# A change to a kernel

A Trainium2 kernel in raw Bass. Each change is traced through the code before it is run; then its result is given, and at the end why.

## The inputs

The reference program's inputs, by name, type and shape:

~~~text
x: float32 [4, 512, 128]
ctx_1024: float32 [4, 32, 128]
L0_attn_Wq: float32 [128, 128]
L0_attn_Wk: float32 [128, 128]
L0_attn_Wv: float32 [128, 128]
L0_attn_Wo: float32 [128, 128]
L0_attn_bo: float32 [128]
L0_xattn_Wq: float32 [128, 1024]
L0_xattn_bq: float32 [1024]
L0_xattn_Wk: float32 [128, 1024]
L0_xattn_bk: float32 [1024]
L0_xattn_Wv: float32 [128, 1024]
L0_xattn_bv: float32 [1024]
L0_xattn_Wo: float32 [1024, 128]
L0_xattn_bo: float32 [128]
L0_ffn_router_w: float32 [128, 8]
L0_ffn_gate_proj: float32 [8, 128, 352]
L0_ffn_up_proj: float32 [8, 128, 352]
L0_ffn_down_proj: float32 [8, 352, 128]
~~~

## The kernel

This version passes the check below. Parts that the changes do not touch are left out, as marked.

~~~python
from contextlib import ExitStack
import concourse.bass as bass
from concourse import mybir
F32 = mybir.dt.float32
BF16 = mybir.dt.bfloat16
F16 = mybir.dt.float16
I32 = mybir.dt.int32
ALU = mybir.AluOpType
ACT = mybir.ActivationFunctionType
AX = mybir.AxisListType
P = 128
B, T, D = 4, 512, 128
NTOK = B * T
NT = NTOK // P
TPB = T // P
H1, DH = 16, 8
H2, DX, M = 16, 64, 32
HM = H2 * M
BM = B * M
NPAIR = H2 // 2
KT4 = HM // P
E, F = 8, 352
NF = -(-F // P)
FP = NF * P
TOPK = 2
NPK = TOPK * NT
NSLOT = TOPK * NTOK // P + E - 1
UNR = 3
NIT = NSLOT // UNR
EPS_Z = 1e-6
EPS_LN = 1e-5
BIG = 1e30
assert NIT * UNR == NSLOT
C_ID = 0
C_TRI = C_ID + P
C_BLK = C_TRI + P
C_SEG = C_BLK + P
C_REV = C_SEG + P
C_IOTA = C_REV + P
C_ONES = C_IOTA + P
C_J128 = C_ONES + P
C_TOK = C_J128 + NSLOT
C_DUMMY = C_TOK + NPK
C_HALF = C_DUMMY + NSLOT
C_EPS = C_HALF + 16
C_NEG = C_EPS + 1
NCONST = C_NEG + 1
VWT_BANK = (1, 2, 4, 5)
VW_BANK = (6, 7, 1, 2)
B_ID, B_STRICT, B_ONE, B_MASK = 0, P, 2 * P, 3 * P
NCONSTB = B_MASK + HM
SEMS = """ld_x0 ld_x1 ld_wqkv ld_wo1 ld_router ld_const ld_tables ld_constb ld_ctx ld_wk ld_wv ld_wq ld_bias ld_wo2 ld_gu ld_dn ld_bo1
 kt_ps vt_ps kt_sb vt_sb g_ps g_sb c_ps c_hi c_r1 c_mid c_r2 c_split csT_ps csT_sb crow_zero crow_ld
 vwt_ps vwt_sb vw_ps vw_sb xb_ready
 qkv_ps er_ready v_ready feat kc_ready kq_ready den_ready z_ready kv_ready u0_ps u1_ps qu_ready intra_ready
 s_ps sblk_ready qt_ps qt_sb inter_ps comb_ready out_ready outT_ps oT_sb wo_ps y1_ready st1_ready var1_ready
 ve1_ready rs1_ready nb1_ready x1_ready x1t_ps x1t_sb sc_ps max_ready sd_ready exp_ready sum_ready rsm_ready pn_ready
 pt_ps pt_sb pv_ps y2_ready st2_ready var2_ready ve2_ready rs2_ready nb2_ready x2_ready x2_ld x2t_ps x2t_sb rt_ps
 logits_ready route e2_ready onehot_ready rank_ps rowsel_ready slot_ps src_ready texp_ready dst_ready gathered xgt_ps xgt_sb
 wb_ready gate_ps up_ps silu_ready a_ready down_ps y_ready z_first z_sum z_st dl_ready z_var z_ve z_rs z_nb zn_ready zn_last out_st""".split()
def decoder_layer(nc, xn, xT, wqkv, wo1, bo1, consts, constb, ctxT, wk, wv, wqT, biases, wo2, router,
                  wgu, wdn, out):
    x2_dram = nc.dram_tensor("x2_rows", (NTOK, D), F32, kind="Internal").ap()
    y_dram = nc.dram_tensor("expert_rows", (TOPK * NTOK + NSLOT * P, D), F32, kind="Internal").ap()
    with ExitStack() as ctx:
        def sb(name, shape, dt=F32):
            return ctx.enter_context(nc.sbuf_tensor(name, shape, dt))
        S = {n: ctx.enter_context(nc.semaphore(n)) for n in SEMS}
        xt_loaded = [ctx.enter_context(nc.semaphore(f"xt_loaded{c}")) for c in range(TPB)]
        x2_stored = [ctx.enter_context(nc.semaphore(f"x2_stored{c}")) for c in range(TPB)]
        y_ld = [ctx.enter_context(nc.semaphore(f"y_ld{g}")) for g in range(4)]
        xg_loaded = [ctx.enter_context(nc.semaphore(f"xg_loaded{c}")) for c in range(UNR)]
        y_scattered = [ctx.enter_context(nc.semaphore(f"y_scattered{c}")) for c in range(UNR)]
        c32 = sb("c32", [P, NCONST])
        cb = sb("cb", [P, NCONSTB], BF16)
        wqkv_sb = sb("wqkv_sb", [P, 3 * D])
        wo1_sb = sb("wo1_sb", [P, D])
        bo1_sb = sb("bo1_sb", [P, D])
        router_sb = sb("router_sb", [P, E])
        wgu_sb = sb("wgu_sb", [P, E * 2 * FP])
        wdn_sb = sb("wdn_sb", [P, E * NF * D])
        ident, tri = c32[:, C_ID:C_ID + P], c32[:, C_TRI:C_TRI + P]
        blockmask, segment = c32[:, C_BLK:C_BLK + P], c32[:, C_SEG:C_SEG + P]
        identb, strictb, onesb = cb[:, B_ID:B_ID + P], cb[:, B_STRICT:B_STRICT + P], cb[:, B_ONE:B_ONE + P]
        causalb = cb[:, B_MASK:B_MASK + HM]
        ctx_sb = sb("ctx_sb", [P, BM])
        early = sb("early", [P, 8 * H2 * DX])
        part = lambda k, n=1: early[:, k * H2 * DX:(k + n) * H2 * DX]
        wk_sb, wv_sb = part(0), part(1)
        wq_sb = part(2).rearrange("p (q d) -> p q d", q=NPAIR)
        wo2_sb = part(3).rearrange("p (q d) -> p q d", q=NPAIR)
        kT = part(4).rearrange("p (q m) -> p q m", q=NPAIR)
        vT = part(5).rearrange("p (q m) -> p q m", q=NPAIR)
        vwT = part(6, 2).rearrange("p (b m) -> p b m", b=B)
        yk = part(0, 4).rearrange("p (k n d) -> p k n d", k=TOPK, d=D)
        z = part(4, 2).rearrange("p (n d) -> p n d", d=D)
        zn = part(6, 2).rearrange("p (n d) -> p n d", d=D)
        bias_sb = sb("bias_sb", [P, 2 * NPAIR + H2 + 1])
        G = sb("G", [P, B, HM])
        VW = sb("VW", [P, B, KT4 * D])
        c_r = sb("c_r", [P, 2, H2])
        c_parts = sb("c_parts", [P, 3, H2], BF16)
        c_partsT = sb("c_partsT", [H2, 3, BM], BF16)
        crow = sb("crow", [P, H2, BM], BF16)
        x_all = sb("x_all", [P, NT, D])
        xb_all = sb("xb_all", [P, NT, D])
        xT_sb = sb("xT_sb", [P, TPB, P])
        ex = sb("ex", [P, 2, 2 * D])
        rl = sb("rl", [P, 2, 2 * D])
        vn = sb("vn", [P, 2, D])
        qk = sb("qk", [P, 2, 2 * D])
        kcum = sb("kcum", [P, D])
        kcq = sb("kcq", [P, D + H1])
        den = sb("den", [P, H1])
        Z = sb("Z", [P, H1])
        kv = sb("kv", [P, 2, DH * D])
        qu = sb("qu", [P, DH * D])
        intra = sb("intra", [P, D])
        osum = sb("osum", [P, D])
        on_t = sb("on_t", [P, D])
        sblk = sb("sblk", [P, D])
        qT = sb("qT", [P, P])
        oT = sb("oT", [P, P])
        y1 = sb("y1", [P, 2, D])
        st = sb("st", [P, 2, 6])
        mv1 = sb("mv1", [P, 2, 2])
        ve = sb("ve", [P, 4])
        negm = sb("negm", [P, 4])
# ... lines 129 to 143 left out
        x2_all = sb("x2_all", [P, NT, D])
# ... lines 145 to 155 left out
        wtop = sb("wtop", [P, TOPK, NT])
# ... lines 157 to 167 left out
        endcmp = sb("endcmp", [P, NSLOT, E])
        texp = sb("texp", [P, NSLOT])
        texpi = sb("texpi", [P, NSLOT], I32)
        rowsel = sb("rowsel", [P, NPK, P], F16)
        tilesel = sb("tilesel", [P, NPK, NSLOT], F16)
        sv = sb("sv", [P, 4, NSLOT])
        src_row = sb("src_row", [P, NSLOT], I32)
        dst_row = sb("dst_row", [P, NSLOT], I32)
        xg = sb("xg", [P, UNR, D])
        xgT = sb("xgT", [P, UNR, P])
        wb = part(4, 4)[:, 0:UNR * 2 * FP].rearrange("p (u f) -> p u f", u=UNR)
        sg = sb("sg", [P, UNR, FP])
        aT = sb("aT", [P, UNR, FP])
        yx = sb("yx", [P, UNR, D])
        stz = sb("stz", [P, NT, 6])
        mvz = sb("mvz", [P, NT, 2])
        vez = sb("vez", [P, NT])
        rsz = sb("rsz", [P, NT])
        negz = sb("negz", [P, NT])
        nbz = sb("nbz", [P, NT])
        ps = [ctx.enter_context(nc.psum_tensor(f"bank{i}", [P, 512], F32)) for i in range(8)]
        block = ctx.enter_context(nc.Block())
        def tile_steps(eng, step, lag):
            for c in range(TPB):
                step(0, c)
            with eng.Fori(1, B) as b:
                for c in range(TPB):
                    step(b, c)
            for c in range(lag):
                step(B, c)
        def on(b, c, lag):
            return not isinstance(b, int) or 0 <= TPB * b + c - lag < NT
        def cnt_of(b, c, lag):
            return TPB * b + (c - lag + 1)
        def carries(b, c, lag):
            k = c - lag
            return 3 * (b + k // TPB) + k % TPB
        def wait(eng, sem, v):
            if not isinstance(v, int) or v > 0:
                eng.wait_ge(sem, v)
        @block.sync
        def _(sp):
            x_rows = xn.rearrange("(n p) d -> p n d", p=P)
            sp.dma_start(xT_sb[:, 0, :], xT[:, 0:P]).then_inc(xt_loaded[0], 16)
            sp.dma_start(wqkv_sb[:], wqkv).then_inc(S["ld_wqkv"], 16)
            sp.dma_start(ctx_sb[:], ctxT).then_inc(S["ld_ctx"], 16)
            sp.dma_start(wk_sb, wk).then_inc(S["ld_wk"], 16)
            sp.dma_start(c32[:, 0:C_REV], consts[:, 0:C_REV]).then_inc(S["ld_const"], 16)
            sp.dma_start(bias_sb[:], biases).then_inc(S["ld_bias"], 16)
            sp.dma_start(wv_sb, wv).then_inc(S["ld_wv"], 16)
            sp.dma_start(wq_sb, wqT).then_inc(S["ld_wq"], 16)
            sp.dma_start(cb[:], constb).then_inc(S["ld_constb"], 16)
            sp.dma_start(wo2_sb, wo2).then_inc(S["ld_wo2"], 16)
            sp.dma_start(xT_sb[:, 1, :], xT[:, P:2 * P]).then_inc(xt_loaded[1], 16)
            sp.dma_start(wo1_sb[:], wo1).then_inc(S["ld_wo1"], 16)
            sp.dma_start(bo1_sb[:], bo1.partition_broadcast(P)).then_inc(S["ld_bo1"], 16)
            sp.dma_start(x_all[:, 0:TPB, :], x_rows[:, 0:TPB, :]).then_inc(S["ld_x0"], 16)
            sp.dma_start(c32[:, C_REV:NCONST], consts[:, C_REV:NCONST]).then_inc(S["ld_tables"], 16)
            for c in range(2, TPB):
                sp.dma_start(xT_sb[:, c, :], xT[:, c * P:(c + 1) * P]).then_inc(xt_loaded[c], 16)
            sp.dma_start(router_sb[:], router).then_inc(S["ld_router"], 16)
            sp.dma_start(x_all[:, TPB:, :], x_rows[:, TPB:, :]).then_inc(S["ld_x1"], 16)
            sp.wait_ge(S["csT_sb"], 1)
            sp.wait_ge(S["crow_zero"], 1)
            for k in range(3):
                sp.dma_start(crow[k:k + 1], c_partsT[:, k, :]).then_inc(S["crow_ld"], 16)
            sp.dma_start(wgu_sb[:], wgu).then_inc(S["ld_gu"], 16)
            sp.dma_start(wdn_sb[:], wdn).then_inc(S["ld_dn"], 16)
            def step(b, c):
                if not isinstance(b, int) or b < B - 1:
                    sp.wait_ge(S["qkv_ps"], cnt_of(b, c, 0))
                    sp.dma_start(xT_sb[:, c, :], xT[:, bass.ds((b + 1) * T + c * P, P)]).then_inc(xt_loaded[c], 16)
                if on(b, c, 4):
                    sp.wait_ge(S["x2_ready"], cnt_of(b, c, 4))
                    sp.dma_start(x2_dram[bass.ds((b - 1) * T + c * P, P), :],
                                 x2_ring[:, c, :]).then_inc(x2_stored[c], 16)
            for c in range(TPB):
                step(0, c)
            with sp.Fori(1, B - 1) as b:
                for c in range(TPB):
                    step(b, c)
            for b in (B - 1, B):
                for c in range(TPB):
                    step(b, c)
            for c in range(TPB):
                sp.wait_ge(x2_stored[c], 16 * (B + 1))
            sp.dma_start(x2_all[:], x2_dram.rearrange("(n p) d -> p n d", p=P)).then_inc(S["x2_ld"], 16)
            for k in range(UNR):
                sp.wait_ge(y_scattered[k], 16 * NIT)
            yv = y_dram[0:TOPK * NTOK, :].rearrange("(k n p) d -> p k n d", p=P, k=TOPK)
            for g in range(4):
                for k in range(TOPK):
                    sp.dma_start(yk[:, k, 4 * g:4 * g + 4, :], yv[:, k, 4 * g:4 * g + 4, :]).then_inc(y_ld[g], 16)
            ov = out.rearrange("(n p) d -> p n d", p=P)
            for g in range(4):
                sp.wait_ge(S["zn_ready"], g + 1)
                if g == 3:
                    sp.wait_ge(S["zn_last"], 1)
                sp.dma_start(ov[:, 4 * g:4 * g + 4, :], zn[:, 4 * g:4 * g + 4, :]).then_inc(S["out_st"], 16)
            sp.wait_ge(S["out_st"], 64)
        @block.tensor
        def _(pe):
            mm = nc.tensor.matmul
            def context_products():
                pe.wait_ge(S["ld_ctx"], 16)
                for w, bank, loaded, done in ((wk_sb, 4, "ld_wk", "kt_ps"), (wv_sb, 6, "ld_wv", "vt_ps")):
                    pe.wait_ge(S[loaded], 16)
                    for q in range(NPAIR):
                        last = mm(ps[bank + q // 4][:, (q % 4) * BM:(q % 4 + 1) * BM], w[:, q * P:(q + 1) * P],
                                  ctx_sb[:], start=True, stop=True)
                    last.then_inc(S[done], 1)
                pe.wait_ge(S["kt_sb"], 1)
                for q in range(NPAIR):
                    last = mm(ps[3][:, 2 * q:2 * q + 2], kT[:, q, :],
                              bias_sb[:, 2 * NPAIR + 2 * q:2 * NPAIR + 2 * q + 2], start=True, stop=True)
                last.then_inc(S["c_ps"], 1)
                def head_products(h, bank, w, t, done):
                    r = slice(DX * (h // NPAIR), DX * (h // NPAIR) + DX)
                    last = mm(ps[bank][:, (h % 4) * BM:(h % 4 + 1) * BM], w[r, h % NPAIR, :], t[r, h % NPAIR, :],
                              start=True, stop=True)
                    if h % 4 == 3:
                        last.then_inc(S[done], 1)
# ... lines 290 to 314 left out
            def step(b, c):
# ... lines 316 to 320 left out
                if on(b, c, 0):
# ... lines 322 to 325 left out
                    pe.wait_ge(xt_loaded[c], 16 * (b + 1))
                    mm(ps[0][:, 0:3 * D], xT_sb[:, c, :], wqkv_sb[:], start=True, stop=True).then_inc(S["qkv_ps"], 1)
                if on(b, c, 2):
                    pe.wait_ge(S["x1_ready"], n(2))
                    wait(pe, S["logits_ready"], n(5))
                    nc.tensor.transpose(ps[4][:, 2 * P:3 * P], x1[:, (c - 2) % TPB, :], ident).then_inc(S["x1t_ps"], 1)
                if on(b, c, 3):
                    pe.wait_ge(S["pn_ready"], n(3))
# ... lines 334 to 351 left out
                if on(b, c, 1):
                    pe.wait_ge(S["out_ready"], n(1))
                    nc.tensor.transpose(ps[7][:, 0:P], on_t[:], ident).then_inc(S["outT_ps"], 1)
                if on(b, c, 3):
                    pe.wait_ge(S["pt_sb"], n(3))
# ... lines 357 to 362 left out
                if on(b, c, 4):
                    pe.wait_ge(S["x2_ready"], n(4))
                    if not on(b, c, 2):
                        wait(pe, S["logits_ready"], n(5))
                    nc.tensor.transpose(ps[4][:, 0:P], x2_ring[:, c, :], ident).then_inc(S["x2t_ps"], 1)
                if on(b, c, 1):
                    pe.wait_ge(S["oT_sb"], n(1))
                    mm(ps[7][:, P:P + D], oT[:], wo1_sb[:], start=True, stop=True).then_inc(S["wo_ps"], 1)
                if on(b, c, 0) and carried:
                    pe.wait_ge(S["feat"], n(0))
                    pe.wait_ge(S["v_ready"], n(0))
                    nc.tensor.transpose(ps[0][:, 0:P], qk[:, c % 2, 0:D], ident).then_inc(S["qt_ps"], 1)
                if on(b, c, 4):
                    pe.wait_ge(S["x2t_sb"], n(4))
                    mm(ps[4][:, P:P + E], x2T[:], router_sb[:], start=True, stop=True).then_inc(S["rt_ps"], 1)
                def running_sum(k):
                    mm(ps[1 + k][:], tri, kv[:, c % 2, k * 512:(k + 1) * 512], start=True,
                       stop=True).then_inc(S[f"u{k}_ps"], 1)
                if first_batch and c == 0:
                    context_products()
# ... lines 383 to 387 left out
                if on(b, c, 0) and carried:
                    pe.wait_ge(S["qt_sb"], carries(b, c, 0))
                    wait(pe, S["y1_ready"], n(1))
                    mm(ps[7][:, 2 * P:2 * P + D], qT[:], sblk[:], start=True, stop=True).then_inc(S["inter_ps"], 1)
                if on(b, c, 0) and c < TPB - 1:
                    if not carried:
                        wait(pe, S["sblk_ready"], carries(b, c, 0))
                    mm(ps[3][:, 0:D], qk[:, c % 2, D:2 * D], vn[:, c % 2, :], start=c == 0, stop=True,
                       skip_group_check=True).then_inc(S["s_ps"], 1)
                if first_batch and c == 3:
                    pe.wait_ge(S["ld_router"], 16)
# ... lines 399 to 401 left out
            mm(ps[0][:, 0:P], strictb, hb, start=True, stop=True)
            mm(ps[0][:, P:2 * P], onesb, hb, start=True, stop=True).then_inc(S["rank_ps"], 1)
            for i in range(NPK):
                if i % 8 == 0:
# ... lines 406 to 411 left out
            def estep(i, u):
                has = lambda lag: not isinstance(i, int) or 0 <= UNR * i + u - lag < NSLOT
                n = lambda lag: UNR * i + (u - lag + 1)
                sl = lambda lag: (u - lag) % UNR
                if has(1):
                    pe.wait_ge(S["wb_ready"], n(1))
                    pe.wait_ge(S["xgt_sb"], n(1))
                    wait(pe, S["silu_ready"], n(2))
                    for k in range(NF):
                        last = mm(ps[0][:, k * P:(k + 1) * P], wb[:, sl(1), k * P:(k + 1) * P], xgT[:, sl(1), :],
                                  start=True, stop=True)
                    last.then_inc(S["gate_ps"], 1)
                if has(0):
                    pe.wait_ge(xg_loaded[u], 16 * (i + 1))
                    wait(pe, S["xgt_sb"], n(1))
                    nc.tensor.transpose(ps[4][:, 0:P], xg[:, u, :], ident).then_inc(S["xgt_ps"], 1)
                if has(1):
                    wait(pe, S["a_ready"], n(2))
                    for k in range(NF):
                        last = mm(ps[1][:, k * P:(k + 1) * P], wb[:, sl(1), FP + k * P:FP + (k + 1) * P],
                                  xgT[:, sl(1), :], start=True, stop=True)
                    last.then_inc(S["up_ps"], 1)
                if has(2):
                    ed = pe.value_load(texpi[0:1, bass.ds(UNR * i + (u - 2), 1)], min_val=0, max_val=E - 1)
                    pe.wait_ge(S["a_ready"], n(2))
                    wait(pe, S["y_ready"], n(3))
                    for k in range(NF):
                        last = mm(ps[3][:, 0:D], aT[:, sl(2), k * P:(k + 1) * P],
                                  wdn_sb[:, bass.ds(ed * (NF * D) + k * D, D)], start=k == 0, stop=k == NF - 1)
                    last.then_inc(S["down_ps"], 1)
            for i in range(2):
                for u in range(UNR):
                    estep(i, u)
            with pe.Fori(2, NIT) as i:
                for u in range(UNR):
                    estep(i, u)
            for u in range(3):
                estep(NIT, u)
        @block.scalar
        def _(ac):
            act_f = nc.scalar.activation
            def context_copies():
                for g in range(4):
                    ac.wait_ge(S["g_ps"], g + 1)
                    act_f(G[:, :, g * P:(g + 1) * P].rearrange("p b (h m) -> p h b m", m=M),
                          ps[4 + g][:].rearrange("p (h b m) -> p h b m", b=B, m=M), ACT.Copy).then_inc(S["g_sb"], 1)
                ac.wait_ge(S["csT_ps"], 1)
                act_f(c_partsT[:].rearrange("p k m -> p (k m)"), ps[3].bitcast(BF16)[0:H2, 0:3 * BM],
                      ACT.Copy).then_inc(S["csT_sb"], 1)
                for b in range(B):
                    ac.wait_ge(S["vw_ps"], b + 1)
                    act_f(VW[:, b, :], ps[VW_BANK[b]][:], ACT.Copy).then_inc(S["vw_sb"], 1)
            def step(b, c):
                n = lambda lag: cnt_of(b, c, lag)
                if on(b, c, 0):
                    s2 = c % 2
                    ac.wait_ge(S["qkv_ps"], n(0))
                    act_f(ex[:, s2, :], ps[0][:, 0:2 * D], ACT.Exp)
                    act_f(rl[:, s2, :], ps[0][:, 0:2 * D], ACT.Relu).then_inc(S["er_ready"], 1)
                if on(b, c, 2):
                    ac.wait_ge(S["x1t_ps"], n(2))
                    act_f(x1T[:], ps[4][:, 2 * P:3 * P], ACT.Copy).then_inc(S["x1t_sb"], 1)
                if on(b, c, 0):
                    act_f(vn[:, c % 2, :], ps[0][:, 2 * D:3 * D], ACT.Copy).then_inc(S["v_ready"], 1)
                if on(b, c, 3):
                    ac.wait_ge(S["pt_ps"], n(3))
                    act_f(pT[:], ps[6][:], ACT.Copy).then_inc(S["pt_sb"], 1)
                if on(b, c, 4):
                    ac.wait_ge(S["nb2_ready"], n(4))
                    ac.wait_ge(x2_stored[c], 16 * b)
                    act_f(x2_ring[:, c, :], y2[:, c % 2, :], ACT.Identity, bias=nb2[:, c % 2:c % 2 + 1],
                          scale=rs2[:, c % 2:c % 2 + 1]).then_inc(S["x2_ready"], 1)
                if on(b, c, 1):
                    ac.wait_ge(S["outT_ps"], n(1))
                    act_f(oT[:], ps[7][:, 0:P], ACT.Copy).then_inc(S["oT_sb"], 1)
                if on(b, c, 4):
                    ac.wait_ge(S["x2t_ps"], n(4))
                    act_f(x2T[:], ps[4][:, 0:P], ACT.Copy).then_inc(S["x2t_sb"], 1)
                if on(b, c, 0) and c > 0:
                    ac.wait_ge(S["qt_ps"], carries(b, c, 0))
                    act_f(qT[:], ps[0][:, 0:P], ACT.Copy).then_inc(S["qt_sb"], 1)
                if on(b, c, 2):
                    ac.wait_ge(S["sd_ready"], n(2))
                    act_f(pr[:, c % 2, :], pr[:, c % 2, :], ACT.Exp, scale=float(DX) ** -0.5).then_inc(S["exp_ready"], 1)
                if on(b, c, 1):
                    s2 = (c - 1) % 2
                    ac.wait_ge(S["nb1_ready"], n(1))
                    act_f(x1[:, (c - 1) % TPB, :], y1[:, s2, :], ACT.Identity, bias=nb1[:, s2:s2 + 1],
                          scale=rs1[:, s2:s2 + 1]).then_inc(S["x1_ready"], 1)
                if isinstance(b, int) and b == 0 and c == 0:
                    context_copies()
            tile_steps(ac, step, 4)
            ac.wait_ge(S["dl_ready"], 1)
            act_f(e2[:], dl[:], ACT.Exp).then_inc(S["e2_ready"], 1)
            ac.preload_act_table_set("silu_and_others")
            ac.wait_ge(S["texp_ready"], 1)
            ac.wait_ge(S["ld_gu"], 16)
            def estep(i, u):
                has = lambda lag: not isinstance(i, int) or 0 <= UNR * i + u - lag < NSLOT
                n = lambda lag: UNR * i + (u - lag + 1)
                if has(0):
                    e = ac.value_load(texpi[0:1, bass.ds(UNR * i + u, 1)], min_val=0, max_val=E - 1)
                    act_f(wb[:, u, :], wgu_sb[:, bass.ds(e * (2 * FP), 2 * FP)], ACT.Copy).then_inc(S["wb_ready"], 1)
                if has(1):
                    ac.wait_ge(S["gate_ps"], n(1))
                    wait(ac, S["a_ready"], n(4))
                    act_f(sg[:, (u - 1) % UNR, :], ps[0][:, 0:FP], ACT.Silu).then_inc(S["silu_ready"], 1)
                if has(0):
                    ac.wait_ge(S["xgt_ps"], n(0))
                    wait(ac, S["up_ps"], UNR * i + u - UNR + 1)
                    act_f(xgT[:, u, :], ps[4][:, 0:P], ACT.Copy).then_inc(S["xgt_sb"], 1)
            for i in range(2):
                for u in range(UNR):
                    estep(i, u)
            with ac.Fori(2, NIT) as i:
                for u in range(UNR):
                    estep(i, u)
            for u in range(3):
                estep(NIT, u)
            for q in range(4):
                ac.wait_ge(S["z_nb"], q + 1)
                for t in range(4 * q, 4 * q + (4 if q < 3 else 2)):
                    last = act_f(zn[:, t, :], z[:, t, :], ACT.Identity, bias=nbz[:, t:t + 1], scale=rsz[:, t:t + 1])
                last.then_inc(S["zn_ready"], 1)
        @block.gpsimd
        def _(pool):
            g = nc.gpsimd
            g.memset(crow[:], 0.0).then_inc(S["crow_zero"], 1)
            def first_residual(k, lo, hi):
                pool.wait_ge(S[f"ld_x{k}"], 16)
                pool.wait_ge(S["ld_bo1"], 16)
                g.tensor_tensor(xb_all[:, lo:hi, :], x_all[:, lo:hi, :], bo1_sb[:].unsqueeze(1).broadcast_to([P, hi - lo, D]),
                                ALU.add).then_inc(S["xb_ready"], 1)
            half = c32[:, C_HALF:C_HALF + 1]
            eps = c32[:, C_EPS:C_EPS + 1]
            neg1 = c32[:, C_NEG:C_NEG + 1]
            def normaliser(k, mv, rs, nb, s2, n):
                pool.wait_ge(S[f"var{k}_ready"], n)
                w = 2 * (k - 1) + s2
                g.tensor_tensor(negm[:, w:w + 1], mv[:, s2, 0:1], neg1, ALU.mult)
                g.tensor_tensor(ve[:, w:w + 1], mv[:, s2, 1:2], eps, ALU.add).then_inc(S[f"ve{k}_ready"], 1)
                pool.wait_ge(S[f"ve{k}_ready"], n)
                g.tensor_tensor(rs[:, s2:s2 + 1], ve[:, w:w + 1], half, ALU.pow).then_inc(S[f"rs{k}_ready"], 1)
                pool.wait_ge(S[f"rs{k}_ready"], n)
                g.tensor_tensor(nb[:, s2:s2 + 1], rs[:, s2:s2 + 1], negm[:, w:w + 1],
                                ALU.mult).then_inc(S[f"nb{k}_ready"], 1)
            def step(b, c):
                n = lambda lag: cnt_of(b, c, lag)
                if on(b, c, 0):
# ... lines 561 to 563 left out
                    g.tensor_tensor(kv[:, s2, :].rearrange("p (d h e) -> p d h e", d=DH, e=DH),
                                    qk[:, s2, D:2 * D].rearrange("p (d h) -> p d h", d=DH).unsqueeze(3)
                                    .broadcast_to([P, DH, H1, DH]),
                                    vn[:, s2, :].rearrange("p (h e) -> p h e", e=DH).unsqueeze(1)
                                    .broadcast_to([P, DH, H1, DH]), ALU.mult).then_inc(S["kv_ready"], 1)
                if isinstance(b, int) and b == 0 and c == 0:
                    first_residual(0, 0, TPB)
# ... lines 571 to 576 left out
                if on(b, c, 2):
                    s2 = (c - 2) % 2
                    pool.wait_ge(S["rsm_ready"], n(2))
                    g.tensor_tensor(pn[:, s2, :].rearrange("p (h m) -> p h m", m=M),
                                    pr[:, s2, :].rearrange("p (h m) -> p h m", m=M),
                                    rsm[:, s2, :].unsqueeze(2).broadcast_to([P, H2, M]), ALU.mult).then_inc(S["pn_ready"], 1)
                if on(b, c, 3):
                    normaliser(2, mv2, rs2, nb2, (c - 3) % 2, n(3))
# ... lines 585 to 588 left out
            for j in range(NSLOT + 6):
                if 0 <= j - 6:
                    t = j - 6
                    if t == 0:
                        pool.wait_ge(S["dst_ready"], 1)
                    pool.wait_ge(S["y_ready"], t + 1)
                    g.indirect_dma_start(y_dram, bass.IndirectOffsetOnAxis(ap=dst_row[:, t:t + 1], axis=0),
                                         yx[:, t % UNR, :], None).then_inc(y_scattered[t % UNR], 16)
                if j < NSLOT:
                    if j >= UNR:
# ... lines 599 to 602 left out
            for q in range(4):
                pool.wait_ge(S["z_var"], q + 1)
                sl = slice(4 * q, 4 * q + 4)
                g.tensor_tensor(vez[:, sl], mvz[:, sl, 1], eps.broadcast_to([P, 4]), ALU.add).then_inc(S["z_ve"], 1)
                pool.wait_ge(S["z_ve"], q + 1)
                g.tensor_tensor(rsz[:, sl], vez[:, sl], c32[:, C_HALF:C_HALF + 4], ALU.pow)
                g.tensor_tensor(negz[:, sl], mvz[:, sl, 0], neg1.broadcast_to([P, 4]), ALU.mult).then_inc(S["z_rs"], 1)
                pool.wait_ge(S["z_rs"], q + 1)
                g.tensor_tensor(nbz[:, sl], rsz[:, sl], negz[:, sl], ALU.mult).then_inc(S["z_nb"], 1)
        @block.vector
        def _(dv):
            v = nc.vector
            TT, TS, STT = v.tensor_tensor, v.tensor_scalar, v.scalar_tensor_tensor
            def context_copies():
# ... lines 617 to 627 left out
                dv.wait_ge(S["c_hi"], 1)
                TT(heads(c_r[:, 0, :]), c_all, heads(c_parts[:, 0, :]), ALU.subtract).then_inc(S["c_r1"], 1)
                dv.wait_ge(S["c_r1"], 1)
                v.tensor_copy(c_parts[:, 1, :], c_r[:, 0, :]).then_inc(S["c_mid"], 1)
                dv.wait_ge(S["c_mid"], 1)
                TT(c_r[:, 1, :], c_r[:, 0, :], c_parts[:, 1, :], ALU.subtract).then_inc(S["c_r2"], 1)
                dv.wait_ge(S["c_r2"], 1)
                v.tensor_copy(c_parts[:, 2, :], c_r[:, 1, :]).then_inc(S["c_split"], 1)
# ... lines 636 to 647 left out
            def step(b, c):
                n = lambda lag: cnt_of(b, c, lag)
                tile = lambda t, lag: t[:, bass.ds(TPB * b + (c - lag), 1), :]
                if on(b, c, 1):
                    dv.wait_ge(S["qu_ready"], n(1))
                    v.tensor_reduce(intra[:], qu[:].rearrange("p (d f) -> p f d", d=DH), AX.X, ALU.add).then_inc(S["intra_ready"], 1)
                if on(b, c, 0):
                    s2 = c % 2
                    dv.wait_ge(S["er_ready"], n(0))
                    STT(qk[:, s2, :], ex[:, s2, :], 1.0, rl[:, s2, :], ALU.min, ALU.add).then_inc(S["feat"], 1)
                if on(b, c, 1) and c > 0:
                    dv.wait_ge(S["s_ps"], carries(b, c, 0))
                    TT(sblk[:], ps[3][:, 0:D], blockmask, ALU.mult).then_inc(S["sblk_ready"], 1)
                if on(b, c, 1) and (c - 1) % TPB:
                    dv.wait_ge(S["intra_ready"], n(1))
# ... lines 663 to 696 left out
                if on(b, c, 1):
                    if isinstance(b, int) and b == 0:
                        dv.wait_ge(S["xb_ready"], min(c, 2))
                    dv.wait_ge(S["wo_ps"], n(1))
                    TT(y1[:, (c - 1) % 2, :].unsqueeze(1), ps[7][:, P:P + D].unsqueeze(1), tile(xb_all, 1),
                       ALU.add).then_inc(S["y1_ready"], 1)
                if on(b, c, 3):
                    dv.wait_ge(S["pv_ps"], n(3))
                    TT(y2[:, (c - 3) % 2, :], ps[6][:, 0:D], x1[:, (c - 3) % TPB, :], ALU.add).then_inc(S["y2_ready"], 1)
                if on(b, c, 1):
                    dv.wait_ge(S["y1_ready"], n(1))
                    v.bn_stats(st[:, 0, :], y1[:, (c - 1) % 2, :]).then_inc(S["st1_ready"], 1)
                if on(b, c, 0):
                    dv.wait_ge(S["den_ready"], n(0))
# ... lines 711 to 713 left out
                if on(b, c, 3):
                    dv.wait_ge(S["y2_ready"], n(3))
                    v.bn_stats(st[:, 1, :], y2[:, (c - 3) % 2, :]).then_inc(S["st2_ready"], 1)
                if on(b, c, 1):
                    v.bn_aggr(mv1[:, (c - 1) % 2, :], st[:, 0, :]).then_inc(S["var1_ready"], 1)
                if on(b, c, 3):
                    dv.wait_ge(S["st2_ready"], n(3))
                if on(b, c, 2):
                    s2 = (c - 2) % 2
                    dv.wait_ge(S["exp_ready"], n(2))
                    v.tensor_reduce(sm[:], pr[:, s2, :].rearrange("p (h m) -> p h m", m=M), AX.X, ALU.add).then_inc(S["sum_ready"], 1)
                if on(b, c, 3):
                    v.bn_aggr(mv2[:, (c - 3) % 2, :], st[:, 1, :]).then_inc(S["var2_ready"], 1)
                if on(b, c, 4):
                    dv.wait_ge(S["rt_ps"], n(4))
                    v.tensor_copy(tile(logits, 4), ps[4][:, P:P + E].unsqueeze(1)).then_inc(S["logits_ready"], 1)
                if on(b, c, 2):
                    dv.wait_ge(S["sum_ready"], n(2))
# ... lines 732 to 734 left out
                def q_times_sum(k):
                    dv.wait_ge(S[f"u{k}_ps"], n(0))
                    return TT(qu[:, 512 * k:512 * k + 512].rearrange("p (a e) -> p a e", e=DH),
                              ps[1 + k][:].rearrange("p (a e) -> p a e", e=DH),
                              qk[:, c % 2, 64 * k:64 * k + 64].unsqueeze(2).broadcast_to([P, 64, DH]), ALU.mult)
# ... lines 740 to 745 left out
            def then(ins):
                count[0] += 1
                ins.then_inc(S["route"], 1)
                dv.wait_ge(S["route"], count[0])
# ... lines 750 to 753 left out
            for k in range(TOPK):
# ... lines 755 to 760 left out
                if k == 0:
                    then(STT(l2nd[:], onehot[:, 0], -3e38, logits[:], ALU.mult, ALU.add))
            TT(hotb[:], onehot[:, 0], onehot[:, 1], ALU.add).then_inc(S["onehot_ready"], 1)
            TT(dl[:], top[:, 1, :], top[:, 0, :], ALU.subtract).then_inc(S["dl_ready"], 1)
            dv.wait_ge(S["rank_ps"], 1)
            totals = ps[0][:, P:2 * P].rearrange("p (n e) -> p e n", e=E)
# ... lines 767 to 790 left out
            for i in range(0, NPK, 8):
                TT(rowsel[:, i:i + 8, :], iota.unsqueeze(1).broadcast_to([P, 8, P]),
                   rowf[:, 0, i:i + 8].unsqueeze(2).broadcast_to([P, 8, P]), ALU.is_equal).then_inc(S["rowsel_ready"], 1)
            dv.wait_ge(S["slot_ps"], 1)
            table = sv[:, 0, :]
            then(v.tensor_copy(table, ps[1][:, 0:NSLOT]))
            then(STT(sv[:, 2, :], table, -1.0, table, ALU.mult, ALU.max))
            TS(src_row[:], sv[:, 2, :], 1.0, -1.0, ALU.max, ALU.add).then_inc(S["src_ready"], 1)
            TS(sv[:, 1, :], sv[:, 2, :], 1.0, -1.0, ALU.max, ALU.add)
            then(TT(endcmp[:], c32[:, C_J128:C_J128 + NSLOT].unsqueeze(2).broadcast_to([P, NSLOT, E]),
                    scan[:, :, NT - 1].unsqueeze(1).broadcast_to([P, NSLOT, E]), ALU.is_ge))
            TS(sv[:, 2, :], table, 0.0, float(NTOK), ALU.is_lt, ALU.mult)
            then(v.tensor_reduce(texp[:], endcmp[:], AX.X, ALU.add))
            TS(texpi[:], texp[:], float(E - 1), None, ALU.min).then_inc(S["texp_ready"], 1)
            STT(sv[:, 3, :], table, 0.0, c32[:, C_DUMMY:C_DUMMY + NSLOT], ALU.is_equal, ALU.mult)
            then(TT(sv[:, 1, :], sv[:, 1, :], sv[:, 2, :], ALU.add))
            TT(dst_row[:], sv[:, 1, :], sv[:, 3, :], ALU.add).then_inc(S["dst_ready"], 1)
            dv.wait_ge(S["e2_ready"], 1)
            then(TS(wtop[:, 1, :], e2[:], 1.0, None, ALU.add))
            then(v.reciprocal(wtop[:, 0, :], wtop[:, 1, :]))
            then(TT(wtop[:, 1, :], wtop[:, 0, :], e2[:], ALU.mult))
            def estep(i, u):
                has = lambda lag: not isinstance(i, int) or 0 <= UNR * i + u - lag < NSLOT
                n = lambda lag: UNR * i + (u - lag + 1)
                sl = (u - 1) % UNR
                if has(3):
                    dv.wait_ge(S["down_ps"], n(3))
                    wait(dv, y_scattered[u], 16 * (i - 1))
                    v.tensor_copy(yx[:, u, :], ps[3][:, 0:D]).then_inc(S["y_ready"], 1)
                if has(1):
                    dv.wait_ge(S["silu_ready"], n(1))
                    dv.wait_ge(S["up_ps"], n(1))
                    wait(dv, S["down_ps"], UNR * i + (u - 1) - UNR + 1)
                    TT(aT[:, sl, :], sg[:, sl, :], ps[1][:, 0:FP], ALU.mult).then_inc(S["a_ready"], 1)
            for i in range(2):
                for u in range(UNR):
                    estep(i, u)
            with dv.Fori(2, NIT) as i:
                for u in range(UNR):
                    estep(i, u)
            for u in range(3):
                estep(NIT, u)
            dv.wait_ge(S["x2_ld"], 16)
            for q in range(4):
                tiles = range(4 * q, 4 * q + 4)
                dv.wait_ge(y_ld[q], 32)
                for t in tiles:
                    last = STT(z[:, t, :], yk[:, 0, t, :], wtop[:, 0, t:t + 1], x2_all[:, t, :], ALU.mult, ALU.add)
                last.then_inc(S["z_first"], 1)
                dv.wait_ge(S["z_first"], q + 1)
                for t in tiles:
                    last = STT(z[:, t, :], yk[:, 1, t, :], wtop[:, 1, t:t + 1], z[:, t, :], ALU.mult, ALU.add)
                last.then_inc(S["z_sum"], 1)
                dv.wait_ge(S["z_sum"], q + 1)
                for t in tiles:
                    last = v.bn_stats(stz[:, t, :], z[:, t, :])
                last.then_inc(S["z_st"], 1)
                dv.wait_ge(S["z_st"], q + 1)
                for t in tiles:
                    last = v.bn_aggr(mvz[:, t, :], stz[:, t, :])
                last.then_inc(S["z_var"], 1)
            dv.wait_ge(S["z_rs"], 4)
            for t in range(NT - 2, NT):
                last = TS(zn[:, t, :], z[:, t, :], mvz[:, t, 0:1], rsz[:, t:t + 1], ALU.subtract, ALU.mult)
            last.then_inc(S["zn_last"], 1)
def layout(inputs):
    import numpy as np
    a = {k: np.asarray(v) for k, v in inputs.items()}
    x = a["x"].reshape(NTOK, D)
    dh = lambda w: w.reshape(D, H1, DH).transpose(0, 2, 1).reshape(D, D)
    wqkv = np.concatenate([dh(a["L0_attn_Wq"]), dh(a["L0_attn_Wk"]), a["L0_attn_Wv"]], axis=1)
    pairs = lambda w: w.reshape(-1, 2, NPAIR, DX).transpose(0, 2, 1, 3).reshape(-1, H2 * DX)
    two = lambda v: pairs(v).reshape(NPAIR, P).T
    bq = np.zeros((2, DX, NPAIR, 2), a["L0_xattn_bq"].dtype)
    for t in range(2):
        bq[t, :, :, t] = two(a["L0_xattn_bq"]).reshape(2, DX, NPAIR)[t]
    biases = np.concatenate([two(a["L0_xattn_bk"]), two(a["L0_xattn_bv"]), bq.reshape(P, H2),
                             a["L0_xattn_bo"].reshape(D, 1)], axis=1)
    dn = a["L0_ffn_down_proj"]
    wdn = np.zeros((E, FP, D), dn.dtype)
    wdn[:, :F] = dn
    wdn = wdn.reshape(E, NF, P, D).transpose(2, 0, 1, 3)
    wgu = np.zeros((D, E, 2, FP), dn.dtype)
    wgu[:, :, 0, :F] = a["L0_ffn_gate_proj"].transpose(1, 0, 2)
    wgu[:, :, 1, :F] = a["L0_ffn_up_proj"].transpose(1, 0, 2)
    i, j = np.arange(P)[:, None], np.arange(P)[None, :]
    c = np.zeros((P, NCONST), np.float32)
    c[:, C_ID:C_ID + P] = i == j
    c[:, C_TRI:C_TRI + P] = i <= j
    c[:, C_BLK:C_BLK + P] = (i % H1) == (j // DH)
    c[:, C_SEG:C_SEG + P] = (j % H1) != 0
    c[:, C_REV:C_REV + P] = E - j % E
    c[:, C_IOTA:C_IOTA + P] = j
    c[:, C_ONES:C_ONES + P] = 1
    c[:, C_J128:C_J128 + NSLOT] = P * np.arange(NSLOT)
    kn = np.arange(NPK)[None, :]
    c[:, C_TOK:C_TOK + NPK] = (P * (kn % NT) + i + 1) * np.where(kn < NT, 1, -1)
    c[:, C_DUMMY:C_DUMMY + NSLOT] = TOPK * NTOK + P * np.arange(NSLOT) + i
    c[:, C_HALF:C_HALF + 16] = -0.5
    c[:, C_EPS] = EPS_LN
    c[:, C_NEG] = -1
    cb = np.zeros((P, NCONSTB), np.float32)
    cb[:, B_ID:B_ID + P] = i == j
    cb[:, B_STRICT:B_STRICT + P] = i < j
    cb[:, B_ONE:B_ONE + P] = 1
    cb[:, B_MASK:B_MASK + HM] = np.where(np.arange(HM)[None, :] % M > i, -BIG, 0)
    return {
        "xn": x, "xT": x.T, "wqkv": wqkv, "wo1": a["L0_attn_Wo"], "bo1": a["L0_attn_bo"].reshape(D),
        "consts": c, "constb": cb.astype(mybir.dt.np(BF16)), "ctxT": a["ctx_1024"].reshape(BM, D).T,
        "wk": pairs(a["L0_xattn_Wk"]), "wv": pairs(a["L0_xattn_Wv"]),
        "wqT": pairs(a["L0_xattn_Wq"]).T.reshape(NPAIR, P, D).transpose(1, 0, 2), "biases": biases,
        "wo2": pairs(a["L0_xattn_Wo"].T).T.reshape(NPAIR, P, D).transpose(1, 0, 2), "router": a["L0_ffn_router_w"],
        "wgu": wgu.reshape(D, E * 2 * FP), "wdn": wdn.reshape(P, E * NF * D),
    }
def kernel(**inputs):
# ... lines 906 to 910 left out
    for name, value in layout(inputs).items():
        value = np.ascontiguousarray(value)
        arrays[f"in_{name}"] = value
        args.append(nc.dram_tensor(f"in_{name}", value.shape, mybir.dt.from_np(value.dtype), kind="ExternalInput").ap())
    out = nc.dram_tensor("out_rows", (NTOK, D), F32, kind="ExternalOutput").ap()
# ... lines 916 to 919 left out
~~~

## The check

Each version is built for the chip and then run in the instruction-level simulator with its race detector on. The run must end, and the outputs must be finite and agree with the reference within bounds. A version can fail by a data race, a semaphore race, a deadlock, NaN or inf, wrong values, a read of memory that it has not written, or a refusal by the build. The simulator fills memory that was never written with NaN and refuses most reads of bytes that still belong to an earlier tile.

## Change 1, to the kernel above

~~~diff
--- before.py
+++ after.py
@@ -45,6 +45,7 @@
 C_EPS = C_HALF + 16
 C_NEG = C_EPS + 1
 NCONST = C_NEG + 1
+Z_BANK = (5, 6, 7, 2)
 VWT_BANK = (1, 2, 4, 5)
 VW_BANK = (6, 7, 1, 2)
 B_ID, B_STRICT, B_ONE, B_MASK = 0, P, 2 * P, 3 * P
@@ -57,7 +58,7 @@
  ve1_ready rs1_ready nb1_ready x1_ready x1t_ps x1t_sb sc_ps max_ready sd_ready exp_ready sum_ready rsm_ready pn_ready
  pt_ps pt_sb pv_ps y2_ready st2_ready var2_ready ve2_ready rs2_ready nb2_ready x2_ready x2_ld x2t_ps x2t_sb rt_ps
  logits_ready route e2_ready onehot_ready rank_ps rowsel_ready slot_ps src_ready texp_ready dst_ready gathered xgt_ps xgt_sb
- wb_ready gate_ps up_ps silu_ready a_ready down_ps y_ready z_first z_sum z_st dl_ready z_var z_ve z_rs z_nb zn_ready zn_last out_st""".split()
+ wb_ready gate_ps up_ps silu_ready a_ready down_ps y_ready diag_ready z_sum z_st dl_ready z_var z_ve z_rs z_nb zn_ready zn_last out_st""".split()
 def decoder_layer(nc, xn, xT, wqkv, wo1, bo1, consts, constb, ctxT, wk, wv, wqT, biases, wo2, router,
                   wgu, wdn, out):
     x2_dram = nc.dram_tensor("x2_rows", (NTOK, D), F32, kind="Internal").ap()
@@ -93,7 +94,6 @@
         vT = part(5).rearrange("p (q m) -> p q m", q=NPAIR)
         vwT = part(6, 2).rearrange("p (b m) -> p b m", b=B)
         yk = part(0, 4).rearrange("p (k n d) -> p k n d", k=TOPK, d=D)
-        z = part(4, 2).rearrange("p (n d) -> p n d", d=D)
         zn = part(6, 2).rearrange("p (n d) -> p n d", d=D)
         bias_sb = sb("bias_sb", [P, 2 * NPAIR + H2 + 1])
         G = sb("G", [P, B, HM])
@@ -104,6 +104,7 @@
         crow = sb("crow", [P, H2, BM], BF16)
         x_all = sb("x_all", [P, NT, D])
         xb_all = sb("xb_all", [P, NT, D])
+        diag = (x_all, xb_all)
         xT_sb = sb("xT_sb", [P, TPB, P])
         ex = sb("ex", [P, 2, 2 * D])
         rl = sb("rl", [P, 2, 2 * D])
@@ -186,6 +187,7 @@
         negz = sb("negz", [P, NT])
         nbz = sb("nbz", [P, NT])
         ps = [ctx.enter_context(nc.psum_tensor(f"bank{i}", [P, 512], F32)) for i in range(8)]
+        z_ps = lambda t: ps[Z_BANK[t // 4]][:, t % 4 * D:(t % 4 + 1) * D]
         block = ctx.enter_context(nc.Block())
         def tile_steps(eng, step, lag):
             for c in range(TPB):
@@ -261,8 +263,8 @@
             ov = out.rearrange("(n p) d -> p n d", p=P)
             for g in range(4):
                 sp.wait_ge(S["zn_ready"], g + 1)
-                if g == 3:
-                    sp.wait_ge(S["zn_last"], 1)
+                if g >= 2:
+                    sp.wait_ge(S["zn_last"], g - 1)
                 sp.dma_start(ov[:, 4 * g:4 * g + 4, :], zn[:, 4 * g:4 * g + 4, :]).then_inc(S["out_st"], 16)
             sp.wait_ge(S["out_st"], 64)
         @block.tensor
@@ -447,6 +449,18 @@
                     estep(i, u)
             for u in range(3):
                 estep(NIT, u)
+            pe.wait_ge(S["x2_ld"], 16)
+            for q in range(4):
+                mm(ps[Z_BANK[q]][:], ident, x2_all[:, 4 * q:4 * q + 4, :].rearrange("p n d -> p (n d)"),
+                   start=True, stop=False)
+            for q in range(4):
+                if q == 0:
+                    pe.wait_ge(S["diag_ready"], 4)
+                pe.wait_ge(y_ld[q], 32)
+                for t in range(4 * q, 4 * q + 4):
+                    for k in range(TOPK):
+                        last = mm(z_ps(t), diag[k][:, t, :], yk[:, k, t, :], start=False, stop=t % 4 == 3 and k == TOPK - 1)
+                last.then_inc(S["z_sum"], 1)
         @block.scalar
         def _(ac):
             act_f = nc.scalar.activation
@@ -530,8 +544,8 @@
                 estep(NIT, u)
             for q in range(4):
                 ac.wait_ge(S["z_nb"], q + 1)
-                for t in range(4 * q, 4 * q + (4 if q < 3 else 2)):
-                    last = act_f(zn[:, t, :], z[:, t, :], ACT.Identity, bias=nbz[:, t:t + 1], scale=rsz[:, t:t + 1])
+                for t in range(4 * q, 4 * q + (4 if q < 2 else 2)):
+                    last = act_f(zn[:, t, :], z_ps(t), ACT.Identity, bias=nbz[:, t:t + 1], scale=rsz[:, t:t + 1])
                 last.then_inc(S["zn_ready"], 1)
         @block.gpsimd
         def _(pool):
@@ -822,37 +836,36 @@
                     dv.wait_ge(S["up_ps"], n(1))
                     wait(dv, S["down_ps"], UNR * i + (u - 1) - UNR + 1)
                     TT(aT[:, sl, :], sg[:, sl, :], ps[1][:, 0:FP], ALU.mult).then_inc(S["a_ready"], 1)
+            def weight_diagonals(k, half):
+                t = slice(half * (NT // 2), (half + 1) * (NT // 2))
+                shape = [P, NT // 2, P]
+                TT(diag[k][:, t, :], ident.unsqueeze(1).broadcast_to(shape),
+                   wtop[:, k, t].unsqueeze(2).broadcast_to(shape), ALU.mult).then_inc(S["diag_ready"], 1)
             for i in range(2):
                 for u in range(UNR):
                     estep(i, u)
+                    if UNR * i + u < 4:
+                        weight_diagonals((UNR * i + u) // 2, (UNR * i + u) % 2)
             with dv.Fori(2, NIT) as i:
                 for u in range(UNR):
                     estep(i, u)
             for u in range(3):
                 estep(NIT, u)
-            dv.wait_ge(S["x2_ld"], 16)
             for q in range(4):
                 tiles = range(4 * q, 4 * q + 4)
-                dv.wait_ge(y_ld[q], 32)
-                for t in tiles:
-                    last = STT(z[:, t, :], yk[:, 0, t, :], wtop[:, 0, t:t + 1], x2_all[:, t, :], ALU.mult, ALU.add)
-                last.then_inc(S["z_first"], 1)
-                dv.wait_ge(S["z_first"], q + 1)
-                for t in tiles:
-                    last = STT(z[:, t, :], yk[:, 1, t, :], wtop[:, 1, t:t + 1], z[:, t, :], ALU.mult, ALU.add)
-                last.then_inc(S["z_sum"], 1)
                 dv.wait_ge(S["z_sum"], q + 1)
                 for t in tiles:
-                    last = v.bn_stats(stz[:, t, :], z[:, t, :])
+                    last = v.bn_stats(stz[:, t, :], z_ps(t))
                 last.then_inc(S["z_st"], 1)
                 dv.wait_ge(S["z_st"], q + 1)
                 for t in tiles:
                     last = v.bn_aggr(mvz[:, t, :], stz[:, t, :])
                 last.then_inc(S["z_var"], 1)
-            dv.wait_ge(S["z_rs"], 4)
-            for t in range(NT - 2, NT):
-                last = TS(zn[:, t, :], z[:, t, :], mvz[:, t, 0:1], rsz[:, t:t + 1], ALU.subtract, ALU.mult)
-            last.then_inc(S["zn_last"], 1)
+            for q in range(2, 4):
+                dv.wait_ge(S["z_rs"], q + 1)
+                for t in range(4 * q + 2, 4 * q + 4):
+                    last = TS(zn[:, t, :], z_ps(t), mvz[:, t, 0:1], rsz[:, t:t + 1], ALU.subtract, ALU.mult)
+                last.then_inc(S["zn_last"], 1)
 def layout(inputs):
     import numpy as np
     a = {k: np.asarray(v) for k, v in inputs.items()}
~~~

### Trace

1. The hunks, in order:
   - `Z_BANK = (5, 6, 7, 2)` is added.
   - Semaphore `z_first` becomes `diag_ready`.
   - The SBUF view `z` is removed.
   - `diag = (x_all, xb_all)` is added.
   - `z_ps(t)` names a 128-column piece of bank 5, 6, 7 or 2.
   - SP waits `zn_last` ≥ g-1 for g = 2, 3.
   - PE gains a tail: four 512-column identity products, then 32 diagonal products, incrementing `z_sum`.
   - ACT normalises from `z_ps(t)`: 4, 4, 2, 2 tiles.
   - DVE gains `weight_diagonals`, loses both STT sums, reads `z_ps` in `bn_stats`, and normalises tiles 10, 11, 14, 15.

2. Does anything still use the old name? `z_first` appeared only in the removed DVE lines. `z[:, t, :]` is replaced in ACT, `bn_stats` and TS. No printed reader remains. No SBUF is added; `diag` reuses tensors of shape [P, 16, 128], which is exactly a 128×128 diagonal per tile.

3. Overwriting `x_all` and `xb_all`: who reads them last? The pool's `first_residual` reads `x_all` and increments `xb_ready`. DVE waits `min(c, 2)` in batch 0, reaching 2 at c = 2. The second residual call is left out, but the printed `ld_x1` load and that wait of 2 fit two increments. `xb_all` is read by the DVE sum that increments `y1_ready`, and DVE waits on that count before `bn_stats`. The diagonals run far later, after routing. No printed access conflicts.

4. `weight_diagonals` runs when `UNR * i + u < 4`: (0,0), (0,1), (0,2), (1,0). The arguments are (0,0), (0,1), (1,0), (1,1), so all four halves are written and `diag_ready` reaches 4. PE waits for 4 before the first diagonal product. The inputs are `ident` and `wtop`. Both parts of `wtop` went through `then(...)`, which waits on `route` after each write. The broadcasts give [P, 8, 128] on each side. Both SBUF inputs start at partition 0.

5. Deadlock through the diagonals? They need no new wait on DVE. PE's new waits sit after its last `estep`. SP's `y_ld` loads need scatters, which need `y_ready`, which DVE gives in `estep` without the tail. SP issues `x2_ld` before those waits. The chain moves forward.

6. The removed DVE waits on loads are `x2_ld` and `y_ld[q]`. PE now takes both: `pe.wait_ge(S["x2_ld"], 16)` before the identity products, and `y_ld[q]` ≥ 32 (two loads of 16) before each group. Each of the 32 requires both full loads, so partial counts cannot satisfy it early. DVE inherits the order through `z_sum`.

7. Are banks 5, 6, 7 and 2 free when PE opens them? `x2_ld` follows every `x2_stored`, hence the last `x2_ready`, hence the attention reads leading to it. Routing reads on DVE precede `y_ready` and `a_ready`, which PE has awaited in `estep`. The expert loop uses banks 0, 1, 3 and 4. No printed late reader of the four banks remains.

8. Accumulation arithmetic: for q = 0, one start=True product writes all 512 columns of bank 5, setting bits everywhere. The eight products for t = 0..3, k = 0, 1 use start=False on 128-column pieces, so they add. The other three opened groups lie in other banks. The Trainium skill's PSUM page states that the flag clears bits only in its own bank, so opening four banks does no harm. The last product of the bank has `stop=True` at t % 4 == 3, k = 1. Values are x2 + w0·y0 + w1·y1; the zeros off the diagonal multiply finite rows, since every token row is scattered. Output width 512 fp32 is exactly one bank.

9. `zn` is `part(6, 2)`; `wb` spans 3·768 = 2304 columns of `part(4, 4)`, overlapping the first 256 columns of `part(6)`, namely `zn` tiles 0 and 1. PE reads `wb` in `estep` before producing `z_sum`, and ACT writes `zn` only after `z_nb`, downstream of it. Ordered.

10. PE against readers in the tail: after `z_sum` = 1, DVE reads bank 5 while PE writes bank 6; then DVE reads 6 while PE writes 7, and last 7 against 2. Each bank is complete when read. `z_sum` is attached to the last product, and matmuls complete in program order.

11. ACT against DVE in the tail. For q = 0, 1 ACT reads banks 5 and 6 after `z_nb` q+1, which follows DVE's `z_var`; DVE has finished those banks. For q = 2, ACT reads bank 7, tiles 8 and 9, after `z_nb` ≥ 3. DVE reads bank 7, tiles 10 and 11, after `dv.wait_ge(S["z_rs"], q + 1)` with value 3. Does any line order the two? ACT waits only on `z_nb`; DVE waits only on `z_rs`. Neither awaits the other's completion.

12. The same for q = 3 in bank 2: DVE starts tiles 14, 15 at `z_rs` ≥ 4, and ACT starts tiles 12, 13 at `z_nb` ≥ 4, one pool multiply later. Overlap is likely, on all 128 partitions. The columns are disjoint and both sides only read. The Trainium skill's PSUM page counts a ScalarE read against a VectorE read on one bank and quadrant as a collision, with wrong data for the readers, disjoint columns included. Before the change the split read SBUF `z`, where no bank is shared.

13. Remaining places: SP waits `zn_last` 1 for g = 2 and 2 for g = 3, matching DVE's two increments; `zn_ready` reaches 4. `bn_stats` and TS take one PSUM input each, legal for DVE; ACT may read PSUM. TS reads `mvz` after `z_rs`, which follows `z_var`.

14. Weighing: dataflow, counts and accumulation close. The one fault left open is the unordered ACT and DVE reading of banks 7 and 2, met at q = 2 or q = 3. The doubt is whether the simulator's detector counts two reads as a bank conflict. If it flags only pairs with a write, the version would pass. The forecast is a PSUM bank conflict, with substantial uncertainty.

Verdict before the run: it fails with a data race (chance of passing: 46 in 100).

### Result

The version failed with a data race.

~~~text
PsumBankConflict: PSUM bank conflict (core 0): Activation READ(bank7) and the earlier DVE READ(bank7) both use PSUM bank 7, partitions 0-31, and nothing orders them: the earlier instruction is DVE instruction #522 and engine Activation is only synchronized with DVE instructions through #512.
Prior Instruction I-2897 : DVE TensorScalarPtr out=[dt.float32@early_set+7552:[[8192, 128], [1, 128]]] in=[dt.float32@bank7_set+384:[[512, 128], [1, 128]], dt.float32@mvz_set+22:[[32, 128], [1, 1]], dt.float32@rsz_set+11:[[16, 128], [1, 1]]] op0=AluOpType.subtract reverse0=False op1=AluOpType.mult reverse1=False apply_transpose=False is_tensor_scalar_addr=False is_scalar_tensor_tensor=False is_tensor_tensor_scan=False negate_second_output=False  update:S[zn_last]++1
Current Instruction I-1674 : ACT Activation wait:S[z_nb]>=3 out=[dt.float32@early_set+7168:[[8192, 128], [1, 128]]] in=[dt.float32@bank7_set:[[512, 128], [1, 128]], dt.float32@nbz_set+8:[[16, 128], [1, 1]], dt.float32@rsz_set+8:[[16, 128], [1, 1]], 0] func=ActivationFunctionType.Identity 
~~~

## Trying a fix

Step 11 found it: Activation, at z_nb >= 3, reads bank 7 for tile 8 beside DVE #522 reading tile 11, seen only through #512. Step 12's bank 2 is alike. One engine per bank is needed: groups 0 to 2 on ACT, group 3 on DVE keep the 12:4 split.

~~~diff
--- before.py
+++ after.py
@@ -263,7 +263,8 @@
             ov = out.rearrange("(n p) d -> p n d", p=P)
             for g in range(4):
-                sp.wait_ge(S["zn_ready"], g + 1)
-                if g >= 2:
-                    sp.wait_ge(S["zn_last"], g - 1)
+                if g < 3:
+                    sp.wait_ge(S["zn_ready"], g + 1)
+                else:
+                    sp.wait_ge(S["zn_last"], 1)
                 sp.dma_start(ov[:, 4 * g:4 * g + 4, :], zn[:, 4 * g:4 * g + 4, :]).then_inc(S["out_st"], 16)
             sp.wait_ge(S["out_st"], 64)
@@ -543,7 +544,7 @@
             for u in range(3):
                 estep(NIT, u)
-            for q in range(4):
+            for q in range(3):
                 ac.wait_ge(S["z_nb"], q + 1)
-                for t in range(4 * q, 4 * q + (4 if q < 2 else 2)):
+                for t in range(4 * q, 4 * q + 4):
                     last = act_f(zn[:, t, :], z_ps(t), ACT.Identity, bias=nbz[:, t:t + 1], scale=rsz[:, t:t + 1])
                 last.then_inc(S["zn_ready"], 1)
@@ -862,9 +863,8 @@
                     last = v.bn_aggr(mvz[:, t, :], stz[:, t, :])
                 last.then_inc(S["z_var"], 1)
-            for q in range(2, 4):
-                dv.wait_ge(S["z_rs"], q + 1)
-                for t in range(4 * q + 2, 4 * q + 4):
-                    last = TS(zn[:, t, :], z_ps(t), mvz[:, t, 0:1], rsz[:, t:t + 1], ALU.subtract, ALU.mult)
-                last.then_inc(S["zn_last"], 1)
+            dv.wait_ge(S["z_rs"], 4)
+            for t in range(12, NT):
+                last = TS(zn[:, t, :], z_ps(t), mvz[:, t, 0:1], rsz[:, t:t + 1], ALU.subtract, ALU.mult)
+            last.then_inc(S["zn_last"], 1)
 def layout(inputs):
     import numpy as np
~~~

ACT reads banks 5, 6 and 7 only after DVE's statistics of each, and DVE alone reads bank 2, so no pair of readers shares a bank unordered. All 16 tiles are written once. The counts change: zn_ready ends at 3 and zn_last at 1, and SP waits for exactly those. The fourth z_nb increment has no waiter, which is harmless. A fault hidden behind the first, such as numerical error in the PE sums, remains a small risk. Chance of passing: 90 in 100.

The patched version passed the check.

The run confirms that no bank conflict or other fault the check looks for is left; the patched version was not run on a chip. The patch cures the fault by giving each bank one normalising engine. One engine per bank is not strictly needed, as the text before the patch has it: a wait that orders ACT's reads and DVE's reads of banks 7 and 2 would satisfy the rule too, just as ACT already reads banks 5 and 6 after DVE's statistics. It gives up the split of groups 2 and 3: DVE now starts at `z_rs` ≥ 4 and takes all of tiles 12 to 15. No run tested bank 2 alone. The pool still computes group 3's `nbz`, which nothing reads.

## Why change 1 failed

The deciding rule stands in both the message and the Trainium skill's PSUM page: two engines may not touch one bank and quadrant unordered, two reads included. Before the change both engines read `z` in SBUF, which has no such rule.

On a chip, overlapping reads raise `PSUM_COLLISION` and mostly return wrong data, by that page. Whether these overlap there was not run.

The trace in hindsight. The forecast was right. Steps 11 and 12 decided it, and both hold. The result settles step 14's doubt whether the detector counts two reads. Step 12's second pair, bank 2 at q = 3, is not named in the message and was not run in isolation; the patched version removes it too, since only DVE normalises from bank 2. Step 3 (second residual add) and step 7 (readers of banks 5, 6, 7 and 2) rest partly on left-out lines.

To carry over. When a result moves from SBUF to PSUM and ScalarE and VectorE split its readers by columns, check that no bank and quadrant is read by both engines without an ordering wait; disjoint columns and read-only use do not help.
